# A change to a kernel

A Trainium2 kernel in raw Bass for eight cores. Each change is traced through the code before it is run; then its result is given, and at the end why.

## The inputs

From the reference program:

~~~python
kernel_name = 'mk_audio_tower_d1_tok_audfeat512_r4_67791e'
~~~

The reference program's inputs, by name, type and shape, before any split over the cores:

~~~text
x: float32 [32, 375, 128]
L0_tok_qkv_w: float32 [128, 384]
L0_tok_qkv_b: float32 [384]
L0_tok_out_w: float32 [128, 128]
L0_tok_out_b: float32 [128]
L0_tok_ffn_w1: float32 [128, 512]
L0_tok_ffn_b1: float32 [512]
L0_tok_ffn_w2: float32 [512, 128]
L0_tok_ffn_b2: float32 [128]
L0_tok_n1_g: float32 [128]
L0_tok_n1_b: float32 [128]
L0_tok_n2_g: float32 [128]
L0_tok_n2_b: float32 [128]
L0_tok_conv_w: float32 [128, 128, 3]
L0_tok_conv_b: float32 [128]
L0_tok_cn_g: float32 [128]
L0_tok_cn_b: float32 [128]
L0_attn_Wq: float32 [64, 128]
L0_attn_Wk: float32 [64, 128]
L0_attn_Wv: float32 [128, 128]
L0_attn_log_lambda: float32 [1]
L0_ffn_Wr: float32 [128, 8]
L0_ffn_br: float32 [8]
L0_ffn_W1: float32 [8, 128, 512]
L0_ffn_b1: float32 [8, 512]
L0_ffn_W2: float32 [8, 512, 128]
L0_ffn_b2: float32 [8, 128]
~~~

## The kernel

This version passes the check below. Parts that the changes do not touch are left out, as marked.

~~~python
from contextlib import ExitStack
import concourse.bass as bass
import numpy as np
from concourse import mybir
ALU = mybir.AluOpType
ACT = mybir.ActivationFunctionType
AX = mybir.AxisListType
F32 = mybir.dt.float32
F32R = mybir.dt.float32r
U32 = mybir.dt.uint32
NCORES = 8
BATCHES, N, C = 32, 375, 128
B = BATCHES // NCORES
G = 2
BG = B // G
H, DK = 8, 16
HP = H // 2
TOP = max(1, min(int(N * 0.25), N - 1))
S = 96
NE = N + 1
NT, TP = 3, 125
TILES = H * NT
FF = 512
NF = FF // 128
NP = (N + 1) // 2
PT_, PR = 2, 94
D2 = 64
E = 8
VW = DK + 1
OW = H * (C + DK)
CHOOSE_BANKS = (0, 2)
HIDDEN_BANKS = ((6, 7, 1), (6, 7, 1, 3, 4, 5))
OUTPUT_BANKS = ((0,), (0, 2))
GATE_LOADS = ((0, 1), (1, 4), (4, E))
EPS = 1e-5
BIG = 3.0e38
SELF_SLOT = S - 1
NSEL = 6
RING = 5
CF, CK = 6, 19
K_BM, K_TOK = 0, H * S
K_ROW, K_M = K_TOK + NT + 1, K_TOK + NT + 1 + NE
K_E8, K_END = K_M + 2, K_M + 2 + E
P_ID, P_W, P_BQ, P_END = 0, 128, 128 + 3 * C, 129 + 3 * C
ORDER = (
    "a0 a0 a0 a0 a0 s0 s0 a0 s0 s0 a0 s0 s0 s0 a1 s0 a1 s0 s0 a1 s0 a1 s0 s1 s1 a1 s1 s1 a1 s1 s1 a1 s1 s1 s1 s1 s1 "
    "s1 a2 c0 a2 a2 a2 c0 c0 c0 s2 a2 c0 a2 s2 c0 a2 s2 c0 s2 a3 a3 c0 c0 c0 c0 a3 s2 a3 a3 s2 a3 s2 s2 a3 c0 s2 s2 "
# ... lines 48 to 55 left out
def run_in_order(stages):
    at = {}
    for word in ORDER.split():
        make = stages.get(word[0])
        if make is None:
            continue
        if word not in at:
            at[word] = make(int(word[1:]))
        next(at[word], None)
    for word, steps in at.items():
        for _ in steps:
            raise ValueError(f"ORDER leaves steps of {word}")
def shape_constants():
    k = np.zeros((128, K_END), np.float32)
    p = np.arange(128)
    col = np.arange(H * S)
    k[:, K_BM:K_BM + H * S] = (p[:, None] // DK == col // S) & (col % S < TOP)
    k[:, K_TOK:K_TOK + NT] = p[:, None] + TP * np.arange(NT)[None]
    k[:, K_ROW:K_ROW + NE] = np.arange(NE)[None]
    k[:, K_M] = p == SELF_SLOT
    k[:, K_M + 1] = p != SELF_SLOT
    k[:, K_E8:K_E8 + E] = np.arange(E)[None]
    return k
def stacking():
    channel, row = np.arange(2 * DK)[:, None], np.arange(128)[None]
    same = (channel // DK == row // (4 * DK)) & (channel % DK == row % DK)
    copy = row % (4 * DK) // DK
    blocks = [same & ((copy < 2) == high) for high in (True, False)]
    for h in range(2):
        blocks += [same & (row // (4 * DK) == h) & ((copy % 2 == 0) == high) for high in (True, False)]
    return np.concatenate(blocks, axis=1).astype(np.float32)
def audio_tower(nc, a, out):
    with ExitStack() as ctx:
        def sb(name, shape, dt=F32):
            return ctx.enter_context(nc.sbuf_tensor(name, shape, dt))
        def passing(shapes, dt=F32R):
            with ExitStack() as place_of:
                return [place_of.enter_context(nc.sbuf_tensor(name, shape, *(own or [dt]))) for name, shape, *own in shapes]
        def sem(name):
            return ctx.enter_context(nc.semaphore(name))
        idx_dram = nc.dram_tensor("top_idx_scratch", [B * H, S], F32, kind="Internal").ap()
        max_dram = nc.dram_tensor("top_max_scratch", [B * H, S], F32, kind="Internal").ap()
        gate_dram = nc.dram_tensor("gate_scratch", [G, E, BG * NP], F32, kind="Internal").ap()
        early = sb("early", [128, P_END])
        ident = early[:, P_ID:P_ID + 128]
        wqkv = early[:, P_W:P_W + 3 * C]
        minus_id = sb("minus_id", [128, 128], F32R)
        kc = sb("shape_consts", [128, K_END])
        bqT = early[:, P_BQ:P_BQ + 1]
        bv_bc = sb("bv_bc", [128, C])
# ... lines 106 to 118 left out
        euler = sb("euler", [128, 1])
        wr = sb("wr", [128, E])
        br_bc = sb("br_bc", [128, E])
        sel_f, = passing([("stacking_loaded", [128, HP * NSEL * 128])], F32)
        pick, = passing([("pick", [128, NT, H * S])])
        mw1, = passing([("mw1", [128, E, FF])], F32)
        mw1_lo = sb("mw1_lo", [128, E, FF], F32R)
# ... lines 126 to 135 left out
        rest_of_x = sb("rest_of_x", [128, B * (NT * C + 2 * NE) - E * NF * C])
        xsum = sb("xsum", [128, B])
        xneg = sb("xneg", [128, B])
        parts = passing([(f"{n}_part{u}", [128, NE]) for n in "qk" for u in range(2)])
        parts = {n: parts[2 * k:2 * k + 2] for k, n in enumerate("qk")}
        h2nT = [sb(f"h2nT{g}", [128, BG * NP]) for g in range(G)]
        gateT = [sb(f"gateT{g}", [128, BG * NP])[0:E] for g in range(G)]
        q_stack, k_stack = passing([("q_stack", [128, RING, NE]), ("k_stack", [128, RING, 2, NE])])
        mw1_hi = sb("mw1_hi", [128, E, FF], F32R)
        h2n_hi, h2n_lo = ([sb(f"h2n_{n}0", [128, BG * NP], F32R)] for n in ("hi", "lo"))
        rest_of_stacks = sb("rest_of_stacks", [128, 3 * RING * NE - E * FF - 2 * BG * NP])
        maxes = sb("maxes", [128, B, H * NT])
        mrow, mwork = (sb(f"choose_rows{u}", [BG * H, N])[:] for u in range(2))
        top_v = sb("top_v", [BG * H, S])
# ... lines 150 to 152 left out
        idx_col = sb("idx_col", [S, B * H])
        xmean = sb("xmean", [128, S])
        vmean = [sb(f"vmean{w}", [S, C]) for w in range(2)]
        sel_r, = passing([("stacking", [128, HP, NSEL, 128])])
        qraw, q_hi0, q_hi1, q_lo0, q_lo1, idx_bc, r1, *keys, v0, v1, qsel = passing(
            [("qraw", [128, NT, C], F32)] + [(f"q_{n}{w}", [128, NT, C], F32R) for n in ("hi", "lo") for w in range(2)]
            + [("idx_bc", [128, H * S], F32), ("r1", [128, NT, C], F32)]
            + [(f"kTc{w}{u}", [128, N], F32) for w in range(2) for u in range(2)]
            + [(f"v{w}", [128, NT, H * VW], F32) for w in range(2)] + [("qsel", [128, H * S], F32)])
        q_hi, q_lo, kTc, v = [q_hi0, q_hi1], [q_lo0, q_lo1], [keys[0:2], keys[2:4]], [v0, v1]
# ... lines 163 to 187 left out
        def both(name, shape, dt=F32):
            return [sb(f"{name}{w}", shape, dt) for w in range(2)]
        x1T = both("x1T", [128, N])
        hT = both("hT", [128, NF, N])
        after = [(hT[w][:].rearrange("p f n -> p (f n)"), NT * C, N + 2) for w in range(2)]
# ... lines 193 to 223 left out
        ps = ctx.enter_context(nc.psum_tensor("ps", [128, 8, 512], F32))
        s_x = sem("s_x_loaded")
        s_w0 = sem("s_weights_of_phase_A_loaded")
        s_w = sem("s_weights_loaded")
        s_w1 = sem("s_experts_first_weights_loaded")
        s_set = sem("s_constants_set")
        s_sel = sem("s_stacking_loaded")
        s_sel_ready = sem("s_stacking_rounded")
        s_minus = sem("s_minus_identity")
        s_lam = sem("s_lambda")
        s_lam_done = sem("s_lambda_scales")
        s_e = sem("s_euler")
        s_end = sem("s_zero_columns")
        A = {n: sem("A_" + n) for n in
             "x_turned xT xneg xcT q_proj k_proj q_hi k_hi q_rem k_rem q_lo k_lo q_pair k_pair q_stack k_stack scores maxed".split()}
        T = {n: sem("T_" + n) for n in "turned rows idx_ready idx_turned idx_col stored chain".split()}
        Hd = {n: sem("H_" + n) for n in "k_proj kTc xmean vmean vmean_out q_proj v_proj q_raw q_hi q_lo v_rows xb".split()}
        names = ("idx_loaded nm_loaded pick place gathered qsel "
# ... lines 242 to 246 left out
        W = {n: sem("B_" + n) for n in names}
        M = {n: sem("M_" + n) for n in "w1_hi w1_lo w2_hi w2_lo hidden relu low y weighed summed gates0 gates1 gates2 out_turned out_ready out_stored".split()}
        chain_f = [sem(f"dve_chain_attention{w}") for w in range(2)]
        chain_k = [sem(f"dve_chain_rest{w}") for w in range(2)]
        early_loads = [
            (early[:, 0:P_W], a["early"][:, 0:P_W]), (early[:, P_W:P_END], a["early"][:, P_W:P_END]),
        ]
        loads = [
            (kc[:], a["consts"]),
            (bv_bc[:], a["v_b"].to_broadcast([128, C])), (bo_bc[:], a["out_b"].to_broadcast([128, C])),
            (lam[:, 0:1], a["log_lambda"].to_broadcast([128, 1])),
            (wo[:], a["out_w"]),
# ... lines 259 to 268 left out
        NLOADS = 16 * len(loads)
        NSET = 20
        xd = a["x"].rearrange("b (t p) c -> b p t c", p=TP)
        od = out.rearrange("b (t p) c -> p b t c", p=PR)
        idx_flat = idx_dram.rearrange("(b h) s -> b (h s)", h=H)
        max_flat = max_dram.rearrange("(b h) s -> b (h s)", h=H)
        def score_bank(n):
            return n % 4 if n < TILES * BG else 2 + n % 2
        def rest_banks(i):
            return (2, 3) if i % 2 == 0 else (4, 5)
        block = ctx.enter_context(nc.Block())
        @block.sync
        def _(sp):
            def x_load(b):
                sp.dma_start(x[0:TP, b], xd[b]).then_inc(s_x, 16)
            x_load(0)
            for dst, src in early_loads:
                sp.dma_start(dst, src).then_inc(s_w0, 16)
            sp.wait_ge(s_sel, 1)
            for p in range(HP):
                rows = slice(2 * DK * p, 2 * DK * p + 2 * DK)
                sp.dma_start(sel_f[rows, NSEL * 128 * p:NSEL * 128 * p + NSEL * 128], a["stacking"]).then_inc(s_sel, 16)
            for b in range(1, B):
                sp.wait_ge(s_x, 16 * b)
                x_load(b)
            for dst, src in loads:
                sp.dma_start(dst, src).then_inc(s_w, 16)
            def choose(g):
                for _ in range(S // 8 + 1):
                    yield
                rows = slice(BG * H * g, BG * H * g + BG * H)
                sp.wait_ge(T["idx_ready"], g + 1)
                sp.dma_start(idx_dram[rows], top_if[:]).then_inc(T["stored"], 16)
                sp.dma_start(max_dram[rows], top_r[:]).then_inc(T["stored"], 16)
                yield
            def attention(b):
                sp.wait_ge(T["stored"], 2 * 16 * (b // BG + 1))
                if b:
                    sp.wait_ge(W["pick"], b)
                else:
                    sp.wait_ge(A["k_pair"], HP * B)
                sp.dma_start(idx_bc[0:TP], idx_flat[b:b + 1].to_broadcast([TP, H * S])).then_inc(W["idx_loaded"], 16)
                yield
                if b:
                    sp.wait_ge(W["s2"], 2 * b)
                else:
                    sp.wait_ge(s_set, NSET)
                for half, row in ((0, 64), (1, 0)):
                    sp.dma_start(qsel[row:row + 1, 384 * half:384 * half + 384],
                                 max_flat[b:b + 1, 384 * half:384 * half + 384]).then_inc(W["nm_loaded"], 16)
                yield
                if b == B - 1:
                    sp.wait_ge(W["gathered"], B)
                    sp.dma_start(mw1[:], a["W1"].rearrange("e p f -> p e f")).then_inc(s_w1, 16)
                for _ in range(2, 8):
                    yield
            def load_gates(g):
                sp.wait_ge(W["gate_out"], 16 * BG * (g + 1))
                if g == 0:
                    sp.wait_ge(W["scattered"], B)
                for k, (first, end) in enumerate(GATE_LOADS):
                    if g:
                        sp.wait_ge(M["weighed"], E * (g - 1) + end)
                    sp.dma_start(gate_bc[:, first:end],
                                 gate_dram[g:g + 1, first:end].to_broadcast([128, end - first, BG * NP])
                                 ).then_inc(M[f"gates{k}"], 16)
            def rest(i):
                for _ in range(17):
                    yield
                sp.wait_ge(W["gateT"], i + 1)
                g, w = divmod(i, BG)
                sp.dma_start(gate_dram[g, :, NP * w:NP * w + NP], gateT[g][:, NP * w:NP * w + NP]).then_inc(W["gate_out"], 16)
                if g and w == BG - 1:
                    load_gates(g)
                yield
            def experts(g):
                if g == 0:
                    load_gates(g)
                for _ in range(4 * E + 2):
                    yield
                sp.wait_ge(M["out_ready"], g + 1)
                for w in range(BG):
                    sp.dma_start(od[:, BG * g + w], h2[g][0:PR, w]).then_inc(M["out_stored"], 16)
                yield
            run_in_order({"c": choose, "f": attention, "k": rest, "m": experts})
            sp.wait_ge(M["out_stored"], 16 * B)
        @block.tensor
        def _(pe):
            mm = nc.tensor.matmul
            tr = nc.tensor.transpose
            def project(b):
                if b == 0:
                    pe.wait_ge(s_w0, 16 * len(early_loads))
                pe.wait_ge(s_x, 16 * (b + 1))
                if b:
                    pe.wait_ge(A["k_stack"], HP * b)
                for t in range(NT):
                    last = tr(ps[:, 4, TP * t:TP * t + TP], x[0:TP, b, t, :], ident[0:TP, 0:TP])
                last.then_inc(A["x_turned"], 1)
                yield
                pe.wait_ge(s_end, 1 + B)
                pe.wait_ge(A["xT"], b + 1)
                if b:
                    pe.wait_ge(A["q_lo"], b)
                    pe.wait_ge(A["k_lo"], b)
                mm(ps[:, 5, 0:NE], wqkv[:, 0:C], xT[:, b, :], start=True, stop=True).then_inc(A["q_proj"], 1)
                pe.wait_ge(A["xcT"], b + 1)
                mm(ps[:, 6, 0:NE], wqkv[:, C:2 * C], xcT[b][:], start=True, stop=True).then_inc(A["k_proj"], 1)
                yield
                if b == 0:
                    pe.wait_ge(s_minus, 1)
                for n, bank in (("q", 5), ("k", 6)):
                    pe.wait_ge(A[n + "_hi"], b + 1)
                    mm(ps[:, bank, 0:NE], minus_id[:], parts[n][0][:], start=False, stop=True,
                       skip_group_check=True).then_inc(A[n + "_rem"], 1)
                yield
                if b == 0:
                    pe.wait_ge(s_sel_ready, 1)
                for p in range(HP):
                    for n, banks in (("q", (7,)), ("k", (4, 5))):
                        if HP * b + p:
                            pe.wait_ge(A[n + "_stack"], HP * b + p)
                        pe.wait_ge(A[n + "_lo"], b + 1)
                        for k, bank in enumerate(banks, start=("q", "k").index(n)):
                            for part in range(2):
                                last = mm(ps[:, bank, 0:NE], sel_r[:, p, 2 * k + part, :], parts[n][part][:],
                                          start=(part == 0), stop=(part == 1))
                        last.then_inc(A[n + "_pair"], 1)
                    yield
            def scores(b):
                for i in range(TILES):
                    n = TILES * b + i
                    back = 4 if b < BG else 2
                    if n >= back:
                        pe.wait_ge(A["maxed"], n - back + 1)
                    h, t = divmod(i, NT)
                    pair = HP * b + h // 2
                    pe.wait_ge(A["q_stack"], pair + 1)
                    pe.wait_ge(A["k_stack"], pair + 1)
                    mm(ps[0:TP, score_bank(n), 0:NE], q_stack[:, pair % RING, TP * t:TP * t + TP],
                       k_stack[:, pair % RING, h % 2, :], start=True, stop=True).then_inc(A["scores"], 1)
                    if i % 2:
                        yield
            def choose(g):
                pe.wait_ge(A["maxed"], TILES * BG * (g + 1))
                for t in range(NT):
                    last = tr(ps[0:BG * H, CHOOSE_BANKS[g], TP * t:TP * t + TP],
                              maxes[0:TP, BG * g:BG * g + BG, t:H * NT:NT].rearrange("p b h -> p (b h)"), ident[0:TP, 0:TP])
                last.then_inc(T["turned"], 1)
                for _ in range(S // 8 + 2):
                    yield
            def rows_of_qv(b):
                if b == 0:
                    pe.wait_ge(s_w, NLOADS)
                pe.wait_ge(A["k_stack"], HP * B)
                if b:
                    pe.wait_ge(Hd["q_raw"], b)
                    pe.wait_ge(Hd["q_hi"], b)
                    pe.wait_ge(Hd["v_rows"], b)
                mm(ps[:, 4, 0:N], wqkv[:, C:2 * C], xcT[b][:, 0:N], start=True, stop=True).then_inc(Hd["k_proj"], 1)
                pe.wait_ge(Hd["xmean"], b + 1)
                mm(ps[0:S, 5, 0:C], xmean[:], wqkv[:, 2 * C:3 * C], start=True, stop=True).then_inc(Hd["vmean"], 1)
                yield
                pe.wait_ge(Hd["kTc"], b + 1)
                for t in range(NT):
                    last = mm(ps[0:TP, 4, C * t:C * t + C], xT[:, b, TP * t:TP * t + TP], wqkv[:, 0:C], start=True, stop=True)
                last.then_inc(Hd["q_proj"], 1)
                pe.wait_ge(Hd["vmean_out"], b + 1)
                for t in range(NT):
                    last = mm(ps[0:TP, 5, C * t:C * t + C], xT[:, b, TP * t:TP * t + TP], wqkv[:, 2 * C:3 * C], start=True, stop=True)
                last.then_inc(Hd["v_proj"], 1)
                yield
            def attention(b):
                w = b % 2
                yield
                if b == 0:
                    pe.wait_ge(T["rows"], 1)
                else:
                    pe.wait_ge(W["e2"], 2 * b)
                pe.wait_ge(Hd["q_hi"], b + 1)
                pe.wait_ge(Hd["q_lo"], b + 1)
                pe.wait_ge(W["pick"], b + 1)
                if b % BG == 0:
                    pe.wait_ge(T["idx_ready"], b // BG + 1)
                    tr(ps[0:S, 0, 384:384 + BG * H], top_if[:], ident[0:BG * H, 0:BG * H]).then_inc(T["idx_turned"], 1)
                for half in range(2):
                    for t in range(NT):
# ... lines 456 to 464 left out
                for t in range(NT):
                    for half in range(2):
                        if t:
                            pe.wait_ge(W[f"e{t - 1}"], 2 * b + half + 1)
                        mm(ps[0:TP, half, 0:384], kTc[w][half][:, TP * t:TP * t + TP],
                           qsel[:, 384 * half:384 * half + 384], start=True, stop=True).then_inc(W[f"s{t}"], 1)
                    yield
                pe.wait_ge(W["e2"], 2 * (b + 1))
                pe.wait_ge(Hd["v_rows"], b + 1)
                if b:
                    pe.wait_ge(W["r1"], b)
                else:
                    pe.wait_ge(A["q_stack"], HP * B)
                for h in range(H):
                    for t in range(NT):
                        last = mm(ps[0:S, 7, VW * h:VW * h + VW], ex[0:TP, t, S * h:S * h + S],
# ... lines 481 to 483 left out
                pe.wait_ge(W["on"], b + 1)
                pe.wait_ge(W["place"], b + 1)
                if b == 0:
                    pe.wait_ge(A["k_lo"], B)
                else:
                    pe.wait_ge(W["attnT"], b)
                for h in range(H):
# ... lines 491 to 501 left out
            def rest(i):
                w = i % 2
                X, Y = rest_banks(i)
# ... lines 505 to 507 left out
                elif i == 0:
                    pe.wait_ge(T["rows"], G)
                else:
                    for n in ("q_raw", "q_hi", "v_rows"):
# ... lines 512 to 659 left out
        def _(act):
            fn = nc.scalar.activation
            def table_ahead(k, f):
                fn(unused[:, k:k + 1], mhalf[:, 0:1], f)
            act.wait_ge(s_set, 1)
            table_ahead(1, ACT.Exp)
            def project(b):
                if b == 0:
                    act.wait_ge(s_w0, 16 * len(early_loads))
                act.wait_ge(A["x_turned"], b + 1)
                fn(xT[:, b, 0:N], ps[:, 4, 0:N], ACT.Identity, accum_out=xsum[:, b:b + 1]).then_inc(A["xT"], 1)
                act.wait_ge(A["xT"], b + 1)
                fn(xneg[:, b:b + 1], xsum[:, b:b + 1], ACT.Copy, scale=-1.0 / N).then_inc(A["xneg"], 1)
                act.wait_ge(A["xneg"], b + 1)
                fn(xcT[b][:, 0:N], ps[:, 4, 0:N], ACT.Identity, bias=xneg[:, b:b + 1]).then_inc(A["xcT"], 1)
                yield
                if b:
                    act.wait_ge(A["q_pair"], HP * b)
                    act.wait_ge(A["k_pair"], HP * b)
                act.wait_ge(A["q_proj"], b + 1)
                fn(parts["q"][0][:], ps[:, 5, 0:NE], ACT.Identity, bias=bqT).then_inc(A["q_hi"], 1)
                act.wait_ge(A["k_proj"], b + 1)
                fn(parts["k"][0][:], ps[:, 6, 0:NE], ACT.Copy).then_inc(A["k_hi"], 1)
                yield
                act.wait_ge(A["q_rem"], b + 1)
                fn(parts["q"][1][:], ps[:, 5, 0:NE], ACT.Identity, bias=bqT).then_inc(A["q_lo"], 1)
                act.wait_ge(A["k_rem"], b + 1)
                fn(parts["k"][1][:], ps[:, 6, 0:NE], ACT.Copy).then_inc(A["k_lo"], 1)
                yield
                for pair in range(HP * b, HP * b + HP):
                    if pair >= RING:
                        act.wait_ge(A["scores"], 2 * NT * (pair - RING + 1))
                    act.wait_ge(A["q_pair"], pair + 1)
                    fn(q_stack[:, pair % RING, :], ps[:, 7, 0:NE], ACT.Copy).then_inc(A["q_stack"], 1)
                    act.wait_ge(A["k_pair"], pair + 1)
                    fn(k_stack[:, pair % RING], ps[:, 4:6, 0:NE], ACT.Copy).then_inc(A["k_stack"], 1)
                    yield
            def part_weights(k):
                e = k % E
                if k == 0:
                    act.wait_ge(s_w1, 16)
                    act.wait_ge(A["scores"], TILES * B)
                if k == E:
                    act.wait_ge(W["r1"], B)
                if k < E:
                    fn(mw1_hi[:, e, :], mw1[:, e, :], ACT.Copy).then_inc(M["w1_hi"], 1)
                else:
                    fn(mw2_hi[:, e], mw2[:, e], ACT.Copy).then_inc(M["w2_hi"], 1)
                yield
            def rows_of_qv(b):
                w = b % 2
                if b == 0:
                    act.wait_ge(s_set, NSET)
                if b:
                    act.wait_ge(Hd["vmean"], b)
                fn(xmean[:], mean_w[:], ACT.Copy, scale=xsum[:, b:b + 1]).then_inc(Hd["xmean"], 1)
                if b >= 2:
                    act.wait_ge(W["s2"], 2 * (b - 1))
                act.wait_ge(Hd["k_proj"], b + 1)
                for u in range(2):
                    last = fn(kTc[w][u][64 * u:64 * u + 64], ps[64 * u:64 * u + 64, 4, 0:N], ACT.Copy)
                last.then_inc(Hd["kTc"], 1)
                if b >= 2:
                    act.wait_ge(W["on"], b - 1)
                act.wait_ge(Hd["vmean"], b + 1)
                fn(vmean[w][:], ps[0:S, 5, 0:C], ACT.Copy).then_inc(Hd["vmean_out"], 1)
                yield
                act.wait_ge(Hd["q_proj"], b + 1)
                if b:
                    act.wait_ge(Hd["q_lo"], b)
                fn(qraw[0:TP].rearrange("p t c -> p (t c)"), ps[0:TP, 4, 0:NT * C], ACT.Copy).then_inc(Hd["q_raw"], 1)
                if b >= 2:
                    act.wait_ge(W["gathered"], b - 1)
                fn(q_hi[w][0:TP].rearrange("p t c -> p (t c)"), ps[0:TP, 4, 0:NT * C], ACT.Copy).then_inc(Hd["q_hi"], 1)
                act.wait_ge(Hd["v_proj"], b + 1)
                if b >= 2:
                    act.wait_ge(W["av"], b - 1)
                for t in range(NT):
                    last = fn(v[w][0:TP, t, 0:H * VW].rearrange("p (h c) -> p h c", c=VW)[:, :, 0:DK],
                              ps[0:TP, 5, C * t:C * t + C].rearrange("p (h c) -> p h c", c=DK), ACT.Copy)
                last.then_inc(Hd["v_rows"], 1)
                yield
# ... lines 742 to 759 left out
            def rest(i):
                w = i % 2
                X, Y = rest_banks(i)
# ... lines 763 to 819 left out
            def experts(g):
                halves = (range(NF // 2), range(NF // 2, NF))
                def relu(e, fs):
                    done = E * g + e
                    if fs[0] == 0 and done >= 2:
                        act.wait_ge(M["y"], 2 * (done - 1))
                        act.wait_ge(M["low"], 2 * (done - 1))
                    for f in fs:
                        act.wait_ge(M["hidden"], NF * done + f + 1)
                        bank, bias = ps[:, HIDDEN_BANKS[g][(NF * e + f) % len(HIDDEN_BANKS[g])], 0:BG * NP], mb1[:, NF * e + f:NF * e + f + 1]
                        fn(mh_hi[e % 2][:, f, :], bank, ACT.Relu, bias=bias)
                        fn(mh[e % 2][:, f, :], bank, ACT.Relu, bias=bias).then_inc(M["relu"], 1)
                if g == 0:
                    act.wait_ge(W["xn1"], B)
# ... lines 834 to 845 left out
        def _(pool):
            g_ = nc.gpsimd
            g_.memset(mhalf[:], -0.5).then_inc(s_set, 1)
            g_.memset(xT[:, :, N:NE], 0.0).then_inc(s_end, 1)
            for u in range(B):
                g_.memset(xcT[u][:, N:NE], 0.0).then_inc(s_end, 1)
            g_.memset(mean_w[:], 1.0 / N).then_inc(s_set, 1)
            g_.memset(qsel[:], 0.0).then_inc(s_set, 1)
            g_.memset(ones_f[:], 1.0).then_inc(s_set, 1)
            for w in range(2):
                for u in range(2):
                    g_.memset(kTc[w][u][:], 0.0).then_inc(s_set, 1)
                g_.memset(v[w][:], 0.0).then_inc(s_set, 1)
                g_.memset(cp[w][:], -BIG).then_inc(s_set, 1)
                g_.memset(ka[w][:], 1.0).then_inc(s_set, 1)
            g_.memset(euler[:], float(np.e)).then_inc(s_e, 1)
            pool.wait_ge(s_e, 1)
            pool.wait_ge(s_set, 14)
            for w in range(2):
                g_.memset(kTc[w][0][64:65, :], 1.0).then_inc(s_set, 1)
                g_.memset(kTc[w][1][0:1, :], 1.0).then_inc(s_set, 1)
                pool.wait_ge(s_set, 16 + 3 * w)
                for t in range(NT):
# ... lines 869 to 871 left out
            for u in range(2):
                g_.memset(opad[u][:].bitcast(F32), 0.0).then_inc(s_lam, 1)
            pool.wait_ge(s_w, NLOADS)
            pool.wait_ge(s_e, 1)
            g_.tensor_tensor(lam[:, 1:2], euler[:], lam[:, 0:1], ALU.pow).then_inc(s_lam, 1)
            def root(k, u, b, rows, nt):
                pool.wait_ge(W[f"veps{k}"], b + 1)
                g_.tensor_tensor(rstd[u][0:rows, 0:nt], veps[u][0:rows, 0:nt], mhalf[0:rows, 0:nt], ALU.pow).then_inc(W[f"rstd{k}"], 1)
            def rows_of_qv(b):
                w = b % 2
                pool.wait_ge(A["x_turned"], b + 1)
                g_.tensor_tensor(x[0:TP, b], x[0:TP, b], bo_bc[0:TP, None, :].to_broadcast([TP, NT, C]), ALU.add).then_inc(Hd["xb"], 1)
                yield
                pool.wait_ge(Hd["q_raw"], b + 1)
                pool.wait_ge(Hd["q_hi"], b + 1)
                g_.tensor_tensor(q_lo[w][0:TP].rearrange("p t c -> p (t c)"), qraw[0:TP].rearrange("p t c -> p (t c)"),
                                 q_hi[w][0:TP].bitcast(F32).rearrange("p t c -> p (t c)"), ALU.subtract).then_inc(Hd["q_lo"], 1)
                yield
# ... lines 890 to 927 left out
            def part_weights(k):
                e = k % E
                if k < E:
                    pool.wait_ge(M["w1_hi"], e + 1)
                    g_.tensor_tensor(mw1_lo[:, e, :], mw1[:, e, :], mw1_hi[:, e, :].bitcast(F32), ALU.subtract).then_inc(M["w1_lo"], 1)
                else:
                    pool.wait_ge(M["w2_hi"], e + 1)
                    g_.tensor_tensor(mw2_lo[:, e], mw2[:, e], mw2_hi[:, e].bitcast(F32), ALU.subtract).then_inc(M["w2_lo"], 1)
                yield
            def experts(g):
                def low(e, half):
                    done, fs = E * g + e, slice(NF // 2 * half, NF // 2 * half + NF // 2)
                    if half == 0 and done >= 2:
                        pool.wait_ge(M["y"], 2 * (done - 1))
                    pool.wait_ge(M["relu"], NF * done + NF // 2 * (half + 1))
                    g_.tensor_tensor(mh_lo[e % 2][:, fs, :], mh[e % 2][:, fs, :], mh_hi[e % 2][:, fs, :].bitcast(F32),
                                     ALU.subtract).then_inc(M["low"], 1)
# ... lines 945 to 956 left out
        def _(dve):
            vv = nc.vector
            cnt = [0]
            vv.memset(sel_f[:], 0.0).then_inc(s_sel, 1)
            dve.wait_ge(s_w0, 16 * len(early_loads))
            vv.tensor_scalar(minus_id[:], ident, -1.0, None, ALU.mult).then_inc(s_minus, 1)
            dve.wait_ge(s_sel, 1 + 16 * HP)
            vv.tensor_copy(sel_r[:].rearrange("p a b c -> p (a b c)"), sel_f[:]).then_inc(s_sel_ready, 1)
            def single(ins):
                cnt[0] += 1
                ins.then_inc(T["chain"], 1)
                dve.wait_ge(T["chain"], cnt[0])
            def scores(b):
                for i in range(TILES):
                    n = TILES * b + i
                    dve.wait_ge(A["scores"], n + 1)
                    vv.tensor_reduce(maxes[0:TP, b, i:i + 1], ps[0:TP, score_bank(n), 0:N], AX.X, ALU.max).then_inc(A["maxed"], 1)
                    if i % 2:
                        yield
            def choose(g):
                dve.wait_ge(T["turned"], g + 1)
                vv.tensor_copy(mrow, ps[0:BG * H, CHOOSE_BANKS[g], 0:N]).then_inc(T["rows"], 1)
                dve.wait_ge(T["rows"], g + 1)
                yield
                src = mrow
                for r in range(S // 8):
                    t8 = top_v[:, 8 * r:8 * r + 8]
                    single(vv.max(t8, src))
                    dst = mwork if src is mrow else mrow
                    last = vv.max_index(top_i[:, 8 * r:8 * r + 8], t8, src)
                    if r < S // 8 - 1:
                        last = vv.match_replace(dst, t8, src, -BIG)
                        src = dst
                    single(last)
                    yield
                if g:
                    dve.wait_ge(T["stored"], 2 * 16 * g)
                    dve.wait_ge(T["idx_turned"], g)
                single(vv.tensor_copy(top_if[:], top_i[:]))
                vv.memset(top_if[:, TOP:S], -1.0)
                single(vv.memset(top_v[:, TOP:S], 0.0))
                vv.tensor_scalar(top_r[:], top_v[:], -1.0, None, ALU.mult).then_inc(T["idx_ready"], 1)
                if g:
                    yield
                    return
                dve.wait_ge(s_lam, 3)
                single(vv.tensor_scalar(lam[:, 1:2], lam[:, 1:2], 0.001, None, ALU.max))
                single(vv.tensor_tensor(lam[:, 2:3], lam[:, 1:2], lam[:, 1:2], ALU.mult))
                single(vv.tensor_scalar(lam[:, 1:2], lam[:, 2:3], 2.0, None, ALU.mult))
                single(vv.reciprocal(lam[:, 2:3], lam[:, 1:2]))
                vv.tensor_scalar(lam[:, 3:4], lam[:, 2:3], -1.0, None, ALU.mult).then_inc(s_lam_done, 1)
                yield
            def chained(at, sem_):
                k = [0]
                def link(ins):
                    k[0] += 1
                    ins.then_inc(sem_, 1)
                    dve.wait_ge(sem_, at + k[0])
                return link, k
            def moments(b, link, u, src, rows, nt, n):
                for t in range(nt):
                    last = vv.bn_stats(st[u][0:rows, t, :], src(t))
                link(last)
                for t in range(nt):
                    last = vv.bn_aggr(mv[u][0:rows, t, :], st[u][0:rows, t, :])
                last.then_inc(W[f"aggr{n}"], 1)
                dve.wait_ge(W[f"aggr{n}"], b + 1)
                vv.tensor_scalar(veps[u][0:rows, 0:nt], mv[u][0:rows, 0:nt, 1], EPS, None, ALU.add).then_inc(W[f"veps{n}"], 1)
            def norm(b, link, u, src, dst, rows, nt, n):
                moments(b, link, u, src, rows, nt, n)
                dve.wait_ge(W[f"rstd{n}"], b + 1)
                for t in range(nt):
                    last = vv.tensor_scalar(dst(t), src(t), mv[u][0:rows, t, 0:1], rstd[u][0:rows, t:t + 1],
                                            ALU.subtract, ALU.mult)
                return last
# ... lines 1032 to 1090 left out
            def rest(i):
                w = i % 2
                u = 1 + w
                X, Y = rest_banks(i)
# ... lines 1095 to 1202 left out
def kernel(**inputs):
# ... lines 1204 to 1208 left out
    tok = {k[4:]: v for k, v in w.items() if k.startswith("tok_")}
    att = {k[5:]: v for k, v in w.items() if k.startswith("attn_")}
    moe = {k[4:]: v for k, v in w.items() if k.startswith("ffn_")}
    laid = {
        "early": _np.concatenate([_np.eye(128, dtype=_np.float32), tok["qkv_w"], tok["qkv_b"][:C, None]], axis=1),
        "stacking": stacking(),
        "consts": shape_constants(),
        "v_b": tok["qkv_b"][2 * C:].reshape(1, C),
        "out_w": tok["out_w"],
# ... lines 1218 to 1240 left out
    for name, value in (("x", x[:B]), *laid.items()):
        aps[name] = nc.dram_tensor(f"in_{name}", value.shape, _mybir.dt.from_np(value.dtype), kind="ExternalInput").ap()
    out = nc.dram_tensor("out_0", (B, NP, C), _mybir.dt.float32, kind="ExternalOutput").ap()
# ... lines 1244 to 1249 left out
~~~

## The check

Each version is built for the chip and then run in the instruction-level simulator with its race detector on. The run must end, and the outputs must be finite and agree with the reference within bounds. A version can fail by a data race, a semaphore race, a deadlock, NaN or inf, wrong values, a read of memory that it has not written, or a refusal by the build. The simulator fills memory that was never written with NaN and refuses most reads of bytes that still belong to an earlier tile.

## Change 1, to the kernel above

~~~diff
--- before.py
+++ after.py
@@ -14,12 +14,13 @@
 G = 2
 BG = B // G
 H, DK = 8, 16
-HP = H // 2
+QG, QH = 2, 4
 TOP = max(1, min(int(N * 0.25), N - 1))
 S = 96
 NE = N + 1
 NT, TP = 3, 125
 TILES = H * NT
+PAIRS = TILES // 2
 FF = 512
 NF = FF // 128
 NP = (N + 1) // 2
@@ -35,13 +36,11 @@
 EPS = 1e-5
 BIG = 3.0e38
 SELF_SLOT = S - 1
-NSEL = 6
-RING = 5
 CF, CK = 6, 19
 K_BM, K_TOK = 0, H * S
 K_ROW, K_M = K_TOK + NT + 1, K_TOK + NT + 1 + NE
 K_E8, K_END = K_M + 2, K_M + 2 + E
-P_ID, P_W, P_BQ, P_END = 0, 128, 128 + 3 * C, 129 + 3 * C
+P_ID, P_WQ, P_WK, P_BQ, P_B4, P_END = 0, 128, 128 + QG * 128, 128 + 2 * QG * 128, 129 + 2 * QG * 128, 129 + 2 * QG * 128 + QG
 ORDER = (
     "a0 a0 a0 a0 a0 s0 s0 a0 s0 s0 a0 s0 s0 s0 a1 s0 a1 s0 s0 a1 s0 a1 s0 s1 s1 a1 s1 s1 a1 s1 s1 a1 s1 s1 s1 s1 s1 "
     "s1 a2 c0 a2 a2 a2 c0 c0 c0 s2 a2 c0 a2 s2 c0 a2 s2 c0 s2 a3 a3 c0 c0 c0 c0 a3 s2 a3 a3 s2 a3 s2 s2 a3 c0 s2 s2 "
@@ -76,14 +75,10 @@
     k[:, K_M + 1] = p != SELF_SLOT
     k[:, K_E8:K_E8 + E] = np.arange(E)[None]
     return k
-def stacking():
-    channel, row = np.arange(2 * DK)[:, None], np.arange(128)[None]
-    same = (channel // DK == row // (4 * DK)) & (channel % DK == row % DK)
-    copy = row % (4 * DK) // DK
-    blocks = [same & ((copy < 2) == high) for high in (True, False)]
-    for h in range(2):
-        blocks += [same & (row // (4 * DK) == h) & ((copy % 2 == 0) == high) for high in (True, False)]
-    return np.concatenate(blocks, axis=1).astype(np.float32)
+def quad_columns(w):
+    out = np.zeros((*w.shape[:-1], QG, QH, 32), np.float32)
+    out[..., :DK] = w.reshape(*w.shape[:-1], QG, QH, DK)
+    return out.reshape(*w.shape[:-1], QG * 128)
 def audio_tower(nc, a, out):
     with ExitStack() as ctx:
         def sb(name, shape, dt=F32):
@@ -98,8 +93,7 @@
         gate_dram = nc.dram_tensor("gate_scratch", [G, E, BG * NP], F32, kind="Internal").ap()
         early = sb("early", [128, P_END])
         ident = early[:, P_ID:P_ID + 128]
-        wqkv = early[:, P_W:P_W + 3 * C]
-        minus_id = sb("minus_id", [128, 128], F32R)
+        wqkv = sb("wqkv", [128, 3 * C])
         kc = sb("shape_consts", [128, K_END])
         bqT = early[:, P_BQ:P_BQ + 1]
         bv_bc = sb("bv_bc", [128, C])
@@ -119,7 +113,6 @@
         euler = sb("euler", [128, 1])
         wr = sb("wr", [128, E])
         br_bc = sb("br_bc", [128, E])
-        sel_f, = passing([("stacking_loaded", [128, HP * NSEL * 128])], F32)
         pick, = passing([("pick", [128, NT, H * S])])
         mw1, = passing([("mw1", [128, E, FF])], F32)
         mw1_lo = sb("mw1_lo", [128, E, FF], F32R)
@@ -136,14 +129,12 @@
         rest_of_x = sb("rest_of_x", [128, B * (NT * C + 2 * NE) - E * NF * C])
         xsum = sb("xsum", [128, B])
         xneg = sb("xneg", [128, B])
-        parts = passing([(f"{n}_part{u}", [128, NE]) for n in "qk" for u in range(2)])
-        parts = {n: parts[2 * k:2 * k + 2] for k, n in enumerate("qk")}
         h2nT = [sb(f"h2nT{g}", [128, BG * NP]) for g in range(G)]
         gateT = [sb(f"gateT{g}", [128, BG * NP])[0:E] for g in range(G)]
-        q_stack, k_stack = passing([("q_stack", [128, RING, NE]), ("k_stack", [128, RING, 2, NE])])
+        q4, k4 = passing([("q_quads", [128, B, QG, NE]), ("k_quads", [128, B, QG, NE])], F32)
         mw1_hi = sb("mw1_hi", [128, E, FF], F32R)
         h2n_hi, h2n_lo = ([sb(f"h2n_{n}0", [128, BG * NP], F32R)] for n in ("hi", "lo"))
-        rest_of_stacks = sb("rest_of_stacks", [128, 3 * RING * NE - E * FF - 2 * BG * NP])
+        rest_of_stacks = sb("rest_of_stacks", [128, 2 * B * QG * NE - E * FF - 2 * BG * NP])
         maxes = sb("maxes", [128, B, H * NT])
         mrow, mwork = (sb(f"choose_rows{u}", [BG * H, N])[:] for u in range(2))
         top_v = sb("top_v", [BG * H, S])
@@ -153,7 +144,6 @@
         idx_col = sb("idx_col", [S, B * H])
         xmean = sb("xmean", [128, S])
         vmean = [sb(f"vmean{w}", [S, C]) for w in range(2)]
-        sel_r, = passing([("stacking", [128, HP, NSEL, 128])])
         qraw, q_hi0, q_hi1, q_lo0, q_lo1, idx_bc, r1, *keys, v0, v1, qsel = passing(
             [("qraw", [128, NT, C], F32)] + [(f"q_{n}{w}", [128, NT, C], F32R) for n in ("hi", "lo") for w in range(2)]
             + [("idx_bc", [128, H * S], F32), ("r1", [128, NT, C], F32)]
@@ -227,15 +217,11 @@
         s_w = sem("s_weights_loaded")
         s_w1 = sem("s_experts_first_weights_loaded")
         s_set = sem("s_constants_set")
-        s_sel = sem("s_stacking_loaded")
-        s_sel_ready = sem("s_stacking_rounded")
-        s_minus = sem("s_minus_identity")
         s_lam = sem("s_lambda")
         s_lam_done = sem("s_lambda_scales")
         s_e = sem("s_euler")
-        s_end = sem("s_zero_columns")
         A = {n: sem("A_" + n) for n in
-             "x_turned xT xneg xcT q_proj k_proj q_hi k_hi q_rem k_rem q_lo k_lo q_pair k_pair q_stack k_stack scores maxed".split()}
+             "x_turned xT xneg xcT q_proj k_proj q_quads k_quads scores maxed".split()}
         T = {n: sem("T_" + n) for n in "turned rows idx_ready idx_turned idx_col stored chain".split()}
         Hd = {n: sem("H_" + n) for n in "k_proj kTc xmean vmean vmean_out q_proj v_proj q_raw q_hi q_lo v_rows xb".split()}
         names = ("idx_loaded nm_loaded pick place gathered qsel "
@@ -249,10 +235,10 @@
         chain_f = [sem(f"dve_chain_attention{w}") for w in range(2)]
         chain_k = [sem(f"dve_chain_rest{w}") for w in range(2)]
         early_loads = [
-            (early[:, 0:P_W], a["early"][:, 0:P_W]), (early[:, P_W:P_END], a["early"][:, P_W:P_END]),
+            (early[:, 0:P_WQ], a["early"][:, 0:P_WQ]), (early[:, P_WQ:P_END], a["early"][:, P_WQ:P_END]),
         ]
         loads = [
-            (kc[:], a["consts"]),
+            (kc[:], a["consts"]), (wqkv[:], a["qkv_w"]),
             (bv_bc[:], a["v_b"].to_broadcast([128, C])), (bo_bc[:], a["out_b"].to_broadcast([128, C])),
             (lam[:, 0:1], a["log_lambda"].to_broadcast([128, 1])),
             (wo[:], a["out_w"]),
@@ -272,8 +258,6 @@
         od = out.rearrange("b (t p) c -> p b t c", p=PR)
         idx_flat = idx_dram.rearrange("(b h) s -> b (h s)", h=H)
         max_flat = max_dram.rearrange("(b h) s -> b (h s)", h=H)
-        def score_bank(n):
-            return n % 4 if n < TILES * BG else 2 + n % 2
         def rest_banks(i):
             return (2, 3) if i % 2 == 0 else (4, 5)
         block = ctx.enter_context(nc.Block())
@@ -284,10 +268,6 @@
             x_load(0)
             for dst, src in early_loads:
                 sp.dma_start(dst, src).then_inc(s_w0, 16)
-            sp.wait_ge(s_sel, 1)
-            for p in range(HP):
-                rows = slice(2 * DK * p, 2 * DK * p + 2 * DK)
-                sp.dma_start(sel_f[rows, NSEL * 128 * p:NSEL * 128 * p + NSEL * 128], a["stacking"]).then_inc(s_sel, 16)
             for b in range(1, B):
                 sp.wait_ge(s_x, 16 * b)
                 x_load(b)
@@ -306,7 +286,7 @@
                 if b:
                     sp.wait_ge(W["pick"], b)
                 else:
-                    sp.wait_ge(A["k_pair"], HP * B)
+                    sp.wait_ge(A["k_proj"], B)
                 sp.dma_start(idx_bc[0:TP], idx_flat[b:b + 1].to_broadcast([TP, H * S])).then_inc(W["idx_loaded"], 16)
                 yield
                 if b:
@@ -361,56 +341,39 @@
                     pe.wait_ge(s_w0, 16 * len(early_loads))
                 pe.wait_ge(s_x, 16 * (b + 1))
                 if b:
-                    pe.wait_ge(A["k_stack"], HP * b)
+                    pe.wait_ge(A["k_quads"], b)
                 for t in range(NT):
                     last = tr(ps[:, 4, TP * t:TP * t + TP], x[0:TP, b, t, :], ident[0:TP, 0:TP])
                 last.then_inc(A["x_turned"], 1)
                 yield
-                pe.wait_ge(s_end, 1 + B)
                 pe.wait_ge(A["xT"], b + 1)
                 if b:
-                    pe.wait_ge(A["q_lo"], b)
-                    pe.wait_ge(A["k_lo"], b)
-                mm(ps[:, 5, 0:NE], wqkv[:, 0:C], xT[:, b, :], start=True, stop=True).then_inc(A["q_proj"], 1)
+                    pe.wait_ge(A["q_quads"], b)
+                for g, bank in ((0, 5), (1, 6)):
+                    last = mm(ps[:, bank, 0:N], early[:, P_WQ + 128 * g:P_WQ + 128 * g + 128], xT[:, b, 0:N], start=True, stop=True)
+                last.then_inc(A["q_proj"], 1)
+                yield
                 pe.wait_ge(A["xcT"], b + 1)
-                mm(ps[:, 6, 0:NE], wqkv[:, C:2 * C], xcT[b][:], start=True, stop=True).then_inc(A["k_proj"], 1)
-                yield
-                if b == 0:
-                    pe.wait_ge(s_minus, 1)
-                for n, bank in (("q", 5), ("k", 6)):
-                    pe.wait_ge(A[n + "_hi"], b + 1)
-                    mm(ps[:, bank, 0:NE], minus_id[:], parts[n][0][:], start=False, stop=True,
-                       skip_group_check=True).then_inc(A[n + "_rem"], 1)
-                yield
-                if b == 0:
-                    pe.wait_ge(s_sel_ready, 1)
-                for p in range(HP):
-                    for n, banks in (("q", (7,)), ("k", (4, 5))):
-                        if HP * b + p:
-                            pe.wait_ge(A[n + "_stack"], HP * b + p)
-                        pe.wait_ge(A[n + "_lo"], b + 1)
-                        for k, bank in enumerate(banks, start=("q", "k").index(n)):
-                            for part in range(2):
-                                last = mm(ps[:, bank, 0:NE], sel_r[:, p, 2 * k + part, :], parts[n][part][:],
-                                          start=(part == 0), stop=(part == 1))
-                        last.then_inc(A[n + "_pair"], 1)
-                    yield
+                for g, bank in ((0, 7), (1, 4)):
+                    last = mm(ps[:, bank, 0:N], early[:, P_WK + 128 * g:P_WK + 128 * g + 128], xcT[b][:, 0:N], start=True, stop=True)
+                last.then_inc(A["k_proj"], 1)
+                yield
             def scores(b):
-                for i in range(TILES):
-                    n = TILES * b + i
-                    back = 4 if b < BG else 2
-                    if n >= back:
-                        pe.wait_ge(A["maxed"], n - back + 1)
-                    h, t = divmod(i, NT)
-                    pair = HP * b + h // 2
-                    pe.wait_ge(A["q_stack"], pair + 1)
-                    pe.wait_ge(A["k_stack"], pair + 1)
-                    mm(ps[0:TP, score_bank(n), 0:NE], q_stack[:, pair % RING, TP * t:TP * t + TP],
-                       k_stack[:, pair % RING, h % 2, :], start=True, stop=True).then_inc(A["scores"], 1)
-                    if i % 2:
-                        yield
+                pe.wait_ge(A["q_quads"], b + 1)
+                pe.wait_ge(A["k_quads"], b + 1)
+                for g in range(QG):
+                    for t in range(NT):
+                        for half in range(2):
+                            n = PAIRS * b + 2 * (NT * g + t) + half
+                            if n >= 2:
+                                pe.wait_ge(A["maxed"], n - 1)
+                            for j in (2 * half, 2 * half + 1):
+                                rows = slice(32 * j, 32 * j + DK)
+                                last = mm(ps[0:TP, j, 0:N], q4[rows, b, g, TP * t:TP * t + TP], k4[rows, b, g, 0:N], start=True, stop=True)
+                            last.then_inc(A["scores"], 1)
+                            yield
             def choose(g):
-                pe.wait_ge(A["maxed"], TILES * BG * (g + 1))
+                pe.wait_ge(A["maxed"], PAIRS * BG * (g + 1))
                 for t in range(NT):
                     last = tr(ps[0:BG * H, CHOOSE_BANKS[g], TP * t:TP * t + TP],
                               maxes[0:TP, BG * g:BG * g + BG, t:H * NT:NT].rearrange("p b h -> p (b h)"), ident[0:TP, 0:TP])
@@ -420,7 +383,7 @@
             def rows_of_qv(b):
                 if b == 0:
                     pe.wait_ge(s_w, NLOADS)
-                pe.wait_ge(A["k_stack"], HP * B)
+                pe.wait_ge(A["k_quads"], B)
                 if b:
                     pe.wait_ge(Hd["q_raw"], b)
                     pe.wait_ge(Hd["q_hi"], b)
@@ -474,7 +437,7 @@
                 if b:
                     pe.wait_ge(W["r1"], b)
                 else:
-                    pe.wait_ge(A["q_stack"], HP * B)
+                    pe.wait_ge(A["k_quads"], B)
                 for h in range(H):
                     for t in range(NT):
                         last = mm(ps[0:S, 7, VW * h:VW * h + VW], ex[0:TP, t, S * h:S * h + S],
@@ -484,7 +447,7 @@
                 pe.wait_ge(W["on"], b + 1)
                 pe.wait_ge(W["place"], b + 1)
                 if b == 0:
-                    pe.wait_ge(A["k_lo"], B)
+                    pe.wait_ge(A["q_quads"], B)
                 else:
                     pe.wait_ge(W["attnT"], b)
                 for h in range(H):
@@ -673,32 +636,21 @@
                 act.wait_ge(A["xneg"], b + 1)
                 fn(xcT[b][:, 0:N], ps[:, 4, 0:N], ACT.Identity, bias=xneg[:, b:b + 1]).then_inc(A["xcT"], 1)
                 yield
-                if b:
-                    act.wait_ge(A["q_pair"], HP * b)
-                    act.wait_ge(A["k_pair"], HP * b)
                 act.wait_ge(A["q_proj"], b + 1)
-                fn(parts["q"][0][:], ps[:, 5, 0:NE], ACT.Identity, bias=bqT).then_inc(A["q_hi"], 1)
+                for g, bank in ((0, 5), (1, 6)):
+                    last = fn(q4[:, b, g, 0:N], ps[:, bank, 0:N], ACT.Identity, bias=early[:, P_B4 + g:P_B4 + g + 1])
+                last.then_inc(A["q_quads"], 1)
+                yield
                 act.wait_ge(A["k_proj"], b + 1)
-                fn(parts["k"][0][:], ps[:, 6, 0:NE], ACT.Copy).then_inc(A["k_hi"], 1)
-                yield
-                act.wait_ge(A["q_rem"], b + 1)
-                fn(parts["q"][1][:], ps[:, 5, 0:NE], ACT.Identity, bias=bqT).then_inc(A["q_lo"], 1)
-                act.wait_ge(A["k_rem"], b + 1)
-                fn(parts["k"][1][:], ps[:, 6, 0:NE], ACT.Copy).then_inc(A["k_lo"], 1)
-                yield
-                for pair in range(HP * b, HP * b + HP):
-                    if pair >= RING:
-                        act.wait_ge(A["scores"], 2 * NT * (pair - RING + 1))
-                    act.wait_ge(A["q_pair"], pair + 1)
-                    fn(q_stack[:, pair % RING, :], ps[:, 7, 0:NE], ACT.Copy).then_inc(A["q_stack"], 1)
-                    act.wait_ge(A["k_pair"], pair + 1)
-                    fn(k_stack[:, pair % RING], ps[:, 4:6, 0:NE], ACT.Copy).then_inc(A["k_stack"], 1)
-                    yield
+                for g, bank in ((0, 7), (1, 4)):
+                    last = fn(k4[:, b, g, 0:N], ps[:, bank, 0:N], ACT.Copy)
+                last.then_inc(A["k_quads"], 1)
+                yield
             def part_weights(k):
                 e = k % E
                 if k == 0:
                     act.wait_ge(s_w1, 16)
-                    act.wait_ge(A["scores"], TILES * B)
+                    act.wait_ge(A["scores"], PAIRS * B)
                 if k == E:
                     act.wait_ge(W["r1"], B)
                 if k < E:
@@ -846,9 +798,6 @@
         def _(pool):
             g_ = nc.gpsimd
             g_.memset(mhalf[:], -0.5).then_inc(s_set, 1)
-            g_.memset(xT[:, :, N:NE], 0.0).then_inc(s_end, 1)
-            for u in range(B):
-                g_.memset(xcT[u][:, N:NE], 0.0).then_inc(s_end, 1)
             g_.memset(mean_w[:], 1.0 / N).then_inc(s_set, 1)
             g_.memset(qsel[:], 0.0).then_inc(s_set, 1)
             g_.memset(ones_f[:], 1.0).then_inc(s_set, 1)
@@ -957,22 +906,19 @@
         def _(dve):
             vv = nc.vector
             cnt = [0]
-            vv.memset(sel_f[:], 0.0).then_inc(s_sel, 1)
-            dve.wait_ge(s_w0, 16 * len(early_loads))
-            vv.tensor_scalar(minus_id[:], ident, -1.0, None, ALU.mult).then_inc(s_minus, 1)
-            dve.wait_ge(s_sel, 1 + 16 * HP)
-            vv.tensor_copy(sel_r[:].rearrange("p a b c -> p (a b c)"), sel_f[:]).then_inc(s_sel_ready, 1)
             def single(ins):
                 cnt[0] += 1
                 ins.then_inc(T["chain"], 1)
                 dve.wait_ge(T["chain"], cnt[0])
             def scores(b):
-                for i in range(TILES):
-                    n = TILES * b + i
+                for i in range(PAIRS):
+                    n = PAIRS * b + i
+                    g, t, half = i // (2 * NT), i // 2 % NT, i % 2
+                    h = QH * g + 2 * half
                     dve.wait_ge(A["scores"], n + 1)
-                    vv.tensor_reduce(maxes[0:TP, b, i:i + 1], ps[0:TP, score_bank(n), 0:N], AX.X, ALU.max).then_inc(A["maxed"], 1)
-                    if i % 2:
-                        yield
+                    vv.tensor_reduce(maxes[0:TP, b, NT * h + t:NT * (h + 2):NT], ps[0:TP, 2 * half:2 * half + 2, 0:N], AX.X,
+                                     ALU.max).then_inc(A["maxed"], 1)
+                    yield
             def choose(g):
                 dve.wait_ge(T["turned"], g + 1)
                 vv.tensor_copy(mrow, ps[0:BG * H, CHOOSE_BANKS[g], 0:N]).then_inc(T["rows"], 1)
@@ -1210,8 +1156,9 @@
     att = {k[5:]: v for k, v in w.items() if k.startswith("attn_")}
     moe = {k[4:]: v for k, v in w.items() if k.startswith("ffn_")}
     laid = {
-        "early": _np.concatenate([_np.eye(128, dtype=_np.float32), tok["qkv_w"], tok["qkv_b"][:C, None]], axis=1),
-        "stacking": stacking(),
+        "early": _np.concatenate([_np.eye(128, dtype=_np.float32), quad_columns(tok["qkv_w"][:, :C]), quad_columns(tok["qkv_w"][:, C:2 * C]),
+                                  tok["qkv_b"][:C, None], quad_columns(tok["qkv_b"][:C]).reshape(QG, 128).T], axis=1),
+        "qkv_w": tok["qkv_w"],
         "consts": shape_constants(),
         "v_b": tok["qkv_b"][2 * C:].reshape(1, C),
         "out_w": tok["out_w"],
~~~

### Trace

1. Inventory, in diff order.
- Constants: `HP`, `NSEL`, `RING` go. `QG, QH = 2, 4` and `PAIRS = 12` arrive, `early` widens to 643 columns, and `ORDER` is unchanged.
- Host: `stacking` gives way to `quad_columns`.
- SBUF: `wqkv` gets its own tensor. `minus_id`, `sel_f`, `sel_r` and `parts` go. `q4` and `k4` replace the stacks, and `rest_of_stacks` is resized.
- Semaphores: `s_sel`, `s_sel_ready`, `s_minus`, `s_end` and the hi/rem/lo/pair/stack names go. `q_quads` and `k_quads` come.
- `score_bank` goes; SP loses the stacking loads and `attention(0)` waits on `k_proj`.
- PE: `project` uses banks 4 to 7, `scores` uses banks 0 to 3 for every `b`, and the waits of `choose`, `rows_of_qv` and `attention` change.
- ACT: `project` evacuates quads, and `part_weights` waits `PAIRS * B`.
- Pool: the zero-column memsets go. DVE: the rounding prologue goes, and one reduce covers two banks.

2. Host layout. `early` is 128 + 256 + 256 + 1 + 2 = 643 columns, and `P_END` = 129 + 512 + 2 = 643. `quad_columns` of a [128,128] weight puts head 4g+j at columns 128g+32j, 16 wide with 16 zeros after. The bias becomes [128, 2], matching `P_B4 + g`. The shapes agree.

3. Space. `q4` and `k4` take 2·4·2·376 = 6016 elements. The overlay is `mw1_hi` 4096 + `h2n` 752 + rest 1168 = 6016. Growth is 1504 B from `early`, `wqkv` and `minus_id` together being 520 + 1536 − 512 = 1544 B, plus 1504 B for the quads. The total cannot be formed from the printed lines. `h2nT` and `gateT` (1504 elements) already fill what `parts` used.

4. Are unwritten columns read once `s_end` is gone? The printed reads are `xT[:, b, 0:N]`, `xcT[b][:, 0:N]`, and slices of `xT` ending at 375. `q4` and `k4` are written and read over 0:N. Column 375 has no printed reader. The removed memsets signalled `s_end` only, so the counts on `s_set` stand.

5. Does `wqkv` arrive before use? It sits in `loads`, counted by `len(loads)`, and its first printed reader follows `pe.wait_ge(s_w, NLOADS)`. `project` now reads `early` after `s_w0` reaches 32.

6. Banks in `project`. For b=0, transposes go to bank 4 and ACT reads it for `xT` and `xcT`. The K matmul into bank 4 waits `xcT` ≥ 1. For b=1 the transposes wait `k_quads` ≥ 1, and banks 5 and 6 wait `q_quads` ≥ 1. Bank 7 is covered by the `k_quads` wait already passed. b=3 repeats this with 3. `rows_of_qv` waits `k_quads` ≥ 4; ACT is strict FIFO, so its earlier read of bank 5 is done.

7. Do the step counts fit the old `ORDER`? `project` shrinks from seven yields to three, and surplus words are absorbed by `next(at[word], None)`. `scores` had 24/2 = 12 yields and has 2·3·2 = 12 now; DVE has 12 as well. No leftover step raises the `ValueError`.

8. Score operands. Rows 32j:32j+16 start at 0, 32, 64, 96, all legal row tiles. Row tile j always writes bank j, so the row-tile collision the Trainium skill's PSUM page describes (two row tiles, one bank) does not arise among these. Both operands are F32.

9. The reduce. For i=11: g=1, t=2, half=1, h=6, giving slice 20:24:3 = columns 20, 23, two outputs for two banks. PE's n for that trip is 12b + 2·5 + 1, the same pair. `choose` reads `t:24:3`, which is head order. Values agree.

10. Reuse between scores. n=0 writes banks 0,1; n=1 writes 2,3; n=2 waits `maxed` ≥ 1; n=47 waits `maxed` ≥ 46. Each waits for the reduce of n−2, which read the same two banks. Within `scores` alone this closes.

11. Who else uses banks 0 to 3? The removed `score_bank(n)` sent all scores of b ≥ 2 to banks 2 and 3. `CHOOSE_BANKS = (0, 2)` puts the transposes of `choose(0)` in bank 0, and `attention` writes `ps[0:TP, half, 0:384]`, banks 0 and 1. Can `scores(2)` now meet `choose(0)`?

12. Run it by hand. The printed `ORDER` has "s1 a2 c0 a2 a2 a2 c0 c0 c0 s2".
- PE on the first `c0` waits `maxed` ≥ 24, transposes into `ps[0:16, 0, 0:375]` and increments `turned` to 1.
- DVE on its first `c0` waits `turned` ≥ 1, runs `vv.tensor_copy(mrow, ps[0:BG * H, CHOOSE_BANKS[g], 0:N])` and increments `rows`.
- PE on the first `s2` has n = 24, half 0, and writes banks 0 and 1 at partitions 0:125. Its waits are `q_quads` ≥ 3, `k_quads` ≥ 3 and `maxed` ≥ 23.

13. Does any of these waits imply the copy is done? `maxed` reached 24 before `turned` was even raised, so `maxed` ≥ 23 is already met. `q_quads` and `k_quads` come from ACT, which in `project(2)` waits on `x_turned`, `xT`, `xneg`, `q_proj` and `k_proj`, all from PE or ACT. `s_x` comes from SP loads chained on themselves. None comes from DVE after the copy. The later PE steps of `choose(0)` are bare yields.

14. The write of n=24 into bank 0 is therefore unordered with DVE's read of rows 0:16 there. Bytes overlap (partitions 0 to 15, columns 0 to 374), so it is a write-after-read hazard on data as well as a same bank and quadrant conflict. n=26 waits `maxed` ≥ 25, whose DVE reduce follows the copy, so n=24 is the one exposed trip. PE usually loses some time in `project(2)`, but that is timing and not an order.

15. `attention(0)` against remaining scores. In the printed part `c0` occurs 12 times and `s2` 10 times, with all of `s3` to come. `attention(0)` waits `T["rows"]` ≥ 1, which used to suffice because late scores stayed off banks 0 and 1. Whether `f0` interleaves with `s3` lies in omitted `ORDER` lines; it would be a second conflict of the same kind.

16. Removed waits elsewhere. `idx_bc` no longer shares bytes with `sel_r`, so SP's wait on `k_proj` is harmless. `part_weights` waits `scores` ≥ 48, which is every pair, before overwriting the quads. No deadlock appears: PE and ACT alternate `q_proj`, `q_quads`, `k_proj`, `k_quads` in order.

17. Weighing. Layout, counts and shapes hold. The loss of the bank split for b ≥ 2 leaves PE's n=24 matmul and DVE's `mrow` copy in bank 0 with no semaphore path. The missing order is present on every schedule, while wrong values need unlucky timing, so the race detector is expected to object first.

Verdict before the run: it fails with a data race (chance of passing: 6 in 100).

### Result

The version failed with a data race.

~~~text
PsumBankConflict: PSUM bank conflict (core 0): PE WRITE(ps) and the earlier DVE READ(ps) both use PSUM bank 0, partitions 0-31, and nothing orders them: the earlier instruction is DVE instruction #25 and engine PE is only synchronized with DVE instructions through #24.
Prior Instruction I-2448 : DVE TensorCopy wait:S[T_turned]>=1 out=[dt.float32@choose_rows0_set:[[375, 16], [1, 375]]] in=[dt.float32@ps_set:[[4096, 16], [1, 375]]]  update:S[T_rows]++1
Current Instruction I-261 :  PE Matmult wait:S[A_maxed]>=23 out=[dt.float32@ps_set:[[4096, 125], [1, 375]]] in=[dt.float32@k_quads_set+1504:[[3008, 16], [1, 375]], dt.float32@q_quads_set+1504:[[3008, 16], [1, 125]]] start_tensor_calc=True stop_tensor_calc=True tile_size=(32, 128) tile_position=(0, 0) 
~~~

## Trying a fix

Steps 12 to 14 found this fault: PE's `A_maxed` >= 23 matmul is n = 24, and DVE #25 is the `mrow` copy from bank 0. Late scores need banks 2 and 3 again, which also closes step 15's conflict with `attention(0)`; sharing them requires `maxed` >= n.

~~~diff
--- before.py
+++ after.py
@@ -367,8 +367,9 @@
                             n = PAIRS * b + 2 * (NT * g + t) + half
                             if n >= 2:
-                                pe.wait_ge(A["maxed"], n - 1)
+                                pe.wait_ge(A["maxed"], n - 1 if b < BG else n)
                             for j in (2 * half, 2 * half + 1):
                                 rows = slice(32 * j, 32 * j + DK)
-                                last = mm(ps[0:TP, j, 0:N], q4[rows, b, g, TP * t:TP * t + TP], k4[rows, b, g, 0:N], start=True, stop=True)
+                                bank = j if b < BG else 2 + j % 2
+                                last = mm(ps[0:TP, bank, 0:N], q4[rows, b, g, TP * t:TP * t + TP], k4[rows, b, g, 0:N], start=True, stop=True)
                             last.then_inc(A["scores"], 1)
                             yield
@@ -917,5 +918,6 @@
                     h = QH * g + 2 * half
                     dve.wait_ge(A["scores"], n + 1)
-                    vv.tensor_reduce(maxes[0:TP, b, NT * h + t:NT * (h + 2):NT], ps[0:TP, 2 * half:2 * half + 2, 0:N], AX.X,
+                    bank = 2 * half if b < BG else 2
+                    vv.tensor_reduce(maxes[0:TP, b, NT * h + t:NT * (h + 2):NT], ps[0:TP, bank:bank + 2, 0:N], AX.X,
                                      ALU.max).then_inc(A["maxed"], 1)
                     yield
~~~

From n = 24 the scores leave banks 0 and 1 to `choose(0)` and `attention(0)`. Every late pair waits for the reduce before it, so row tiles 0 and 2, and 1 and 3, cannot meet in one bank. That reduce belongs to the preceding score word, as each late word required before, so no new deadlock is expected. The remaining risk is a reader of column 375 or an old score count in omitted lines. Chance of passing: 84 in 100.

The patched version passed the check.

The patched version passed, so the reported bank 0 conflict is gone; it was not run on a chip. The patch cures the fault and gives up late alternation between two bank pairs: each late pair waits for the previous reduce. Whether step 15's conflict was there to close rests on left-out `ORDER` lines. A `T["rows"]` wait before n = 24 would mend the reported pair alone. No hunk was tested alone.

## Why change 1 failed

Before the change, `score_bank(n)` kept scores of b ≥ 2 in banks 2 and 3, away from the `mrow` copy; the change deletes it. The deciding rule comes from the message and the Trainium skill's PSUM page: two engines may not access one bank and quadrant without an order between them. By that page an overlap on a chip raises `PSUM_COLLISION` and can corrupt data; whether the timing overlaps is not run.

The trace in hindsight. The forecast was right. Steps 12 to 14 decided it. Step 3 is false where it says "Growth is 1504 B from `early`, `wqkv` and `minus_id`": those give 520 + 1536 − 512 = 1544 B, and the quads add 376 elements, 1504 B, for 3048 B. Step 15 rests on left-out `ORDER` lines. Its second conflict was not reported and stays open for the failing version; the patched version keeps scores of b ≥ 2 off banks 0 and 1.

To carry over. When a change drops a function that moves later tiles to other PSUM banks, list every other user of the banks they now enter, and check that an order holds, in one direction or the other, between each access by one engine and each access by another to the same bank and quadrant. Here the first new write had to wait for the copy's read, and the `maxed` count that it waited for came before that read.
